# A change to a kernel

A Trainium2 kernel in Tile. Each change is traced through the code before it is run; then its result is given, and at the end why.

## The kernel

This version passes the check below. Parts that the changes do not touch are left out, as marked.

~~~python
import math
from contextlib import ExitStack
import numpy as np
import concourse.bacc as bacc
import concourse.bass as bass
import concourse.tile as tile
from concourse import mybir
from concourse.bass_utils import run_bass_kernel_spmd
F32 = mybir.dt.float32
AF = mybir.ActivationFunctionType
ALU = mybir.AluOpType
AX = mybir.AxisListType
PSUM = bass.MemoryType.PSUM
DRAM = bass.MemoryType.DRAM
P = 128
B = 4
HH = 56
TOK = HH * HH
NB = 448
NBLK = TOK // NB
# ... lines 21 to 25 left out
def bc(ap, axis, n):
    ap = ap.unsqueeze(axis)
    shape = list(ap.shape)
    shape[axis] = n
    return ap.to_broadcast(shape)
def blk(j):
    return slice(j * NB, (j + 1) * NB)
class Env:
    pass
# ... lines 35 to 62 left out
        flat = a.reshape(len(a), -1)
# ... lines 64 to 71 left out
    for n, shape, c in places:
# ... lines 73 to 81 left out
    k.nident = pool.tile([P, P], F32, name="c_nident")
    nc.vector.tensor_scalar_mul(k.nident, k.ident, -1.0)
    k.ones = pool.tile([P, P], F32, name="c_ones")
# ... lines 85 to 89 left out
    k.ones_px = pool.tile([P, P], F32, name="c_ones_px")
    nc.vector.memset(k.ones_px, 1.0 / (HH * P))
    k.eps = pool.tile([P, 1], F32, name="c_eps")
# ... lines 93 to 114 left out
def load_weights(k, pool, I, prefix, w=None, only=None, but=(), queue=None):
# ... lines 116 to 127 left out
    st = pool.tile([P, NBLK, 6], F32, tag=tag + "st", name="gn_st")
    for j in range(NBLK):
        nc.vector.bn_stats(st[:, j, :], xt[:, blk(j)])
    mv = pool.tile([P, 2], F32, tag=tag + "mv", name="gn_mv")
    nc.vector.bn_aggr(mv, st.rearrange("p a b -> p (a b)"))
    ps = psum.tile([P, 512], F32, tag="mm", name="gn_ps")
    nc.tensor.matmul(ps[:, 0:1], k.g4, mv[:, 0:1], start=True, stop=True)
    mr = pool.tile([P, 2], F32, tag=tag + "mr", name="gn_mr")
# ... lines 136 to 149 left out
    for j0 in range(0, NBLK, 4):
        js = list(range(j0, min(j0 + 4, NBLK)))
        n = 32 * len(js)
        pv = psum.tile([P, 512], F32, tag="acc", name="ln_pv")
# ... lines 154 to 157 left out
            sq = pool.tile([P, NB], F32, tag="sq", name="ln_sq", bufs=2)
# ... lines 159 to 170 left out
        k.nc.scalar.activation(out, ps, AF.Identity, bias=bias)
    else:
        k.nc.vector.tensor_scalar_add(out, ps, bias)
def copy(k, i, out, ps):
    if i % 2:
        k.nc.scalar.copy(out, ps)
    else:
        k.nc.vector.tensor_copy(out, ps)
def window_attention(k, w, xw, xf):
    nc, tc = k.nc, k.tc
    scale = 1.0 / math.sqrt(32.0)
    with ExitStack() as es:
        big = es.enter_context(tc.tile_pool(name="w_big", bufs=1))
        wk = es.enter_context(tc.tile_pool(name="w_wk", bufs=2))
        ps_s = es.enter_context(tc.tile_pool(name="w_ps_s", bufs=1, space=PSUM))
        psum = es.enter_context(tc.tile_pool(name="w_ps", bufs=2, space=PSUM))
        mr = group_norm_stats(k, wk, psum, xw, "g")
# ... lines 188 to 242 left out
    scale = 1.0 / math.sqrt(32.0)
# ... lines 244 to 249 left out
        big = es.enter_context(tc.tile_pool(name="w_big", bufs=1))
        wk = es.enter_context(tc.tile_pool(name="w_wk", bufs=2))
        psum = es.enter_context(tc.tile_pool(name="w_ps", bufs=2, space=PSUM))
        es.enter_context(tc.manual_schedule(engines={mybir.EngineType.PE, mybir.EngineType.Activation,
                                                     mybir.EngineType.DVE}))
# ... lines 255 to 269 left out
        scores, values, outs, columns = {}, {}, {}, {}
        def bank():
            return psum.tile([P, 512], F32, tag="mm", name="w_mm", bufs=4)
# ... lines 273 to 339 left out
    scale = 1.0 / math.sqrt(32.0)
    with ExitStack() as es:
        big = es.enter_context(tc.tile_pool(name="a_big", bufs=1))
        wk = es.enter_context(tc.tile_pool(name="a_wk", bufs=3))
        psum = es.enter_context(tc.tile_pool(name="a_ps", bufs=2, space=PSUM))
# ... lines 345 to 362 left out
        for c0 in range(0, NKC, 4):
# ... lines 364 to 414 left out
def fast_attention(k, w, xf):
    nc, tc = k.nc, k.tc
    scale = 1.0 / math.sqrt(32.0)
    heads = [slice(32 * h, 32 * h + 32) for h in range(4)]
    half = (slice(0, 64), slice(64, 128))
    with ExitStack() as es:
        big = es.enter_context(tc.tile_pool(name="f_big", bufs=1))
# ... lines 422 to 426 left out
        with tc.tile_pool(name="f_ln", bufs=2) as lk, tc.tile_pool(name="f_ps0", bufs=2, space=PSUM) as psum, \
# ... lines 428 to 454 left out
        wk = es.enter_context(tc.tile_pool(name="f_wk", bufs=2))
        ps = es.enter_context(tc.tile_pool(name="f_ps", bufs=1, space=PSUM))
        oT = big.tile([P, TOK], F32, name="f_oT")
        late = []
        n = 0
        def bank(turn):
            return ps.tile([P, (4, 3)[turn], 512], F32, tag="s%d" % turn, name="f_s%d" % turn)
        def slots(j, c):
            s = (96 * j + 4 * c) % RING
            return ring[:, s:s + 4, :]
        def sums(j, c, acc):
            if 0 < c < SUMMED:
                nc.vector.tensor_add(acc, slots(j, 0) if c == 1 else acc, slots(j, c))
# ... lines 468 to 493 left out
        with tc.manual_schedule(engines={mybir.EngineType.PE}):
# ... lines 495 to 533 left out
    nc.tensor.matmul(centred, k.centre, src, start=True, stop=True)
    squares[j] = pool.tile([P, centred.shape[1]], F32, tag="sq", name="n_sq")
    nc.scalar.activation(squares[j], centred, AF.Square)
def inverse_deviation(k, pool, psum, squares, bufs=2):
    nc = k.nc
    n = squares.shape[1]
    pv = psum.tile([P, 512], F32, tag="v", name="n_pv")
# ... lines 541 to 545 left out
def attention_bias(k, w, pool):
    nc = k.nc
    with k.tc.tile_pool(name="b_ps", bufs=1, space=PSUM) as psum:
        ps = psum.tile([P, 512], F32, name="b_p")
# ... lines 550 to 558 left out
        for i, (n, bias) in enumerate((("bvo", w.bo), ("fbq", w.bq), ("fbk", w.bk), ("fbv", w.bv))):
# ... lines 560 to 569 left out
    st = wk.tile([P, NBLK, 6], F32, name="i_st")
# ... lines 571 to 573 left out
    mv = wk.tile([P, 2], F32, name="i_mv")
    nc.vector.bn_aggr(mv, st.rearrange("p a b -> p (a b)"))
    ps = psum.tile([P, 512], F32, tag="mm", name="i_ps")
    nc.tensor.matmul(ps[:, 0:1], k.g4, mv[:, 0:1], start=True, stop=True)
    yield
    mr = k.mr[:, b, :]
# ... lines 580 to 588 left out
    sq = wk.tile([P, TOK], F32, name="i_sq")
    nc.scalar.activation(sq, x, AF.Square, bias=t[:, 0:1], scale=mr[:, 1:2])
    k.squares[b] = sq
    yield
def input_norms(k, x, pool, wk, psum, between):
    nc = k.nc
    k.mr = pool.tile([P, B, 2], F32, name="mr0")
    k.longest = pool.tile([1, 1], F32, name="longest")
    k.squares = {}
    tops = wk.tile([P, NBLK], F32, name="i_tops", bufs=1)
    banks = {}
    def measure(b):
        sq = k.squares.pop(b)
        for j in range(NBLK):
            n = NBLK * b + j
            q = n % 4
            if q == 0:
                banks[n // 4] = psum.tile([P, 512], F32, tag="i_len", name="i_len", bufs=3)
# ... lines 607 to 610 left out
    steps = [norm_steps(k, x[b], b, wk, psum) for b in range(B)]
    for _ in range(NBLK + 1):
# ... lines 613 to 622 left out
    for _ in between:
# ... lines 624 to 627 left out
    pt = psum.tile([P, 512], F32, tag="i_len", name="i_pt", bufs=3)
    nc.tensor.matmul(pt[0:1, :P], top, k.ident, start=True, stop=True)
    nc.vector.tensor_reduce(k.longest, pt[0:1, :P], AX.X, ALU.max)
def score_bounds(k, w, bounds, wk, psum, limits=(76.0, 64.0)):
    nc = k.nc
    ps = psum.tile([1, 2, 2, 2, P], F32, tag="z_p", name="z_p", bufs=1)
    for layer in range(2):
        for i, (wt, bias) in enumerate(((w.wq, w.bq), (w.wk, w.bk))):
            sq = wk.tile([P, P], F32, name="z_sq", bufs=4)
# ... lines 637 to 647 left out
        both = wk.tile([1, 2, 2, P], F32, name="z_both")
# ... lines 649 to 654 left out
        both, limit = bounds[layer]
# ... lines 656 to 673 left out
def mlp(k, w, xf, xw, x1, st):
    nc, tc = k.nc, k.tc
    N = 8 * WIN
    with ExitStack() as es:
        big = es.enter_context(tc.tile_pool(name="m_big", bufs=1))
        wk = es.enter_context(tc.tile_pool(name="m_wk", bufs=2))
        psum = es.enter_context(tc.tile_pool(name="m_ps", bufs=2, space=PSUM))
# ... lines 681 to 689 left out
        es.enter_context(tc.manual_schedule(engines={mybir.EngineType.PE}))
        squares = {}
# ... lines 692 to 700 left out
        for wi, ts in enumerate(parts):
# ... lines 702 to 719 left out
def edge_layer(k, w, x1, st):
# ... lines 721 to 724 left out
    with ExitStack() as es:
        big = es.enter_context(tc.tile_pool(name="e_big", bufs=1))
        wk = es.enter_context(tc.tile_pool(name="e_wk", bufs=2))
        psum = es.enter_context(tc.tile_pool(name="e_ps", bufs=2, space=PSUM))
        def bank():
            return psum.tile([P, 512], F32, tag="mm", name="e_mm")
        mr = group_norm_factors(k, wk, bank, st)
# ... lines 732 to 763 left out
        with tc.manual_schedule(engines={mybir.EngineType.PE, mybir.EngineType.Activation, mybir.EngineType.DVE}):
# ... lines 765 to 768 left out
            for j in range(NBLK):
# ... lines 770 to 772 left out
                at = {"d": 0, "p": nd}
# ... lines 774 to 797 left out
                sums = wk.tile([P, 4, NB], F32, name="e_sums")
# ... lines 799 to 817 left out
RS = np.r_[0:14, 40:56]
# ... lines 819 to 822 left out
def l2_constants():
# ... lines 824 to 843 left out
    def stacked(m):
        o = np.zeros((2, 64) + m.shape[2:])
        o[:, :56] = np.moveaxis(m, 1, 0)
        return o.reshape((P,) + m.shape[2:])
    c["fs"] = np.stack([stacked(pad(fh(RS, v)).transpose(0, 2, 1, 3).reshape(56, 2, P))
                        for v in (s, s * math.sqrt(2))], 1)
    fr = [stacked(pad(fh(RR, v))[:, 0]) for v in (s * math.sqrt(2), s)]
    c["fr"] = np.stack([fr[0], fr[1] @ sym], 1)
    v = fh(np.arange(56), 1.0 / NPIX)
    c["fx"] = stacked(v[:, 0])
    c["fv"] = np.concatenate([v, np.zeros((8,) + v.shape[1:]), v, np.zeros((8,) + v.shape[1:])])
    t = 2 * np.pi * np.outer(np.arange(56), h) / 56
# ... lines 856 to 863 stand in the diff
            m[:, 30 * ri + n] = (2 * (0 < r < 14), r not in (40, 41), 0 < r < 14, 0.5)
            if r == 42:
                m[:, 30 * ri + n] = (ri == 0, 1, 1, 1)
    c["qm"] = m.reshape(P, 4)
    m = np.zeros((2, 4, 16, 5))
    for ri in range(2):
        for n, r in enumerate((12, 13, 40, 41)):
            m[ri, n, :] = (r < 14, 0, r >= 40, 1, 2 * ri - 1)
            m[ri, n, 0, 0] *= 2
            m[ri, n, 0, 3] = 0.5
    c["qm4"] = m.reshape(P, 5)
    return {n: np.ascontiguousarray(v, f) for n, v in c.items()}
def l2_host(i):
# ... lines 877 to 900 left out
    at = [list(RS).index(r) for r in (12, 13, 40, 41)]
# ... lines 902 to 926 left out
    pv = np.stack([g["wPs"][0], g["wVs"][:, 0]])
# ... lines 928 to 943 left out
def normed_images(k, w, st, b, pools, x2d, xad, ready):
    nc = k.nc
    wk, psum = pools
    def tiny(name):
        return wk.tile([P, HH], F32, name="s_" + name)
# ... lines 949 to 962 left out
    mv = wk.tile([P, 2], F32, name="s_mv")
    nc.vector.bn_aggr(mv, rows.rearrange("p a b -> p (a b)"))
    ps = psum.tile([P, 512], F32, tag="t", name="s_pt")
    nc.tensor.matmul(ps[:, 0:1], k.g4, mv[:, 0:1], start=True, stop=True)
    half = [rows[:, :, i] for i in range(6)]
    mean, sq, d = tiny("mean"), tiny("sq"), tiny("d")
# ... lines 969 to 974 left out
    mr = wk.tile([P, 2], F32, name="s_mr")
# ... lines 976 to 1007 left out
    wk, psum = pools
    z = wk.tile([P, 33, 2 * HH], F32, name="s_z")
    xf = x.rearrange("p t h -> p (t h)")
    for t0 in range(0, HH, 14):
        ps = psum.tile([P, 512], F32, tag="row", name="s_pr")
# ... lines 1013 to 1021 left out
    for c0, c1, v in C_BLOCKS_S:
        ps = psum.tile([P, 512], F32, tag="acc", name="s_ps")
# ... lines 1024 to 1029 left out
    for ri in range(2):
# ... lines 1031 to 1033 left out
        ps = psum.tile([P, 512], F32, tag="acc", name="s_pr2")
        for i, (c0, c1, v) in enumerate(blocks):
# ... lines 1036 to 1038 left out
        for i, (c0, c1, v) in enumerate(blocks):
# ... lines 1040 to 1043 left out
    for c0 in range(0, 32, 4):
        ps = psum.tile([P, 512], F32, tag="acc", name="s_px")
# ... lines 1046 to 1050 left out
def spectra(k, w, st, x2d, xad):
# ... lines 1052 to 1055 left out
    with ExitStack() as es:
        wk = es.enter_context(tc.tile_pool(name="s_wk", bufs=2))
        psum = es.enter_context(tc.tile_pool(name="s_ps", bufs=3, space=PSUM))
        tiny = es.enter_context(tc.tile_pool(name="s_pt", bufs=1, space=PSUM))
        es.enter_context(tc.manual_schedule(engines={mybir.EngineType.PE, mybir.EngineType.Activation,
                                                     mybir.EngineType.DVE}))
# ... lines 1062 to 1064 left out
        for _ in norms[0]:
# ... lines 1066 to 1072 left out
def value_weights(k, I, w, dd):
    nc, tc = k.nc, k.tc
    with ExitStack() as es:
        wk = es.enter_context(tc.tile_pool(name="d_wk", bufs=1))
        load_weights(k, wk, I, "w2_", w, ("V", "Vrev", "P"))
        half = wk.tile([32, 2, HH], F32, name="d_half")
# ... lines 1079 to 1093 left out
        for ri in range(2):
            flat = d[:, ri].rearrange("p c r -> p (c r)")
# ... lines 1096 to 1119 left out
def attention_weights(k, I, w, st):
    nc, tc = k.nc, k.tc
    with ExitStack() as es:
        big = es.enter_context(tc.tile_pool(name="q_big", bufs=1))
        wk = es.enter_context(tc.tile_pool(name="q_wk", bufs=2))
# ... lines 1125 to 1127 left out
        g4 = big.tile([P, 2, 1, HEADS], F32, name="q_g4")
        score_weights(nc, wk, w.qk4[:, :, 0].rearrange("p x r (c h) -> p x r c h", c=1), w.qk4[:, :, 1], w.qks, k.qm4, g4)
        nc.vector.tensor_scalar_mul(g4[:, 1], g4[:, 1], k.qm4[:, 4:5])
        T = big.tile([P, B, 64], F32, name="q_T")
# ... lines 1132 to 1138 left out
        pv = big.tile([112, 16], F32, name="q_pv")
# ... lines 1140 to 1142 left out
        with tc.tile_pool(name="q_ps0", bufs=2, space=PSUM) as psum:
# ... lines 1144 to 1154 left out
        with tc.tile_pool(name="q_ps", bufs=1, space=PSUM) as psum:
            for bp in range(2):
# ... lines 1157 to 1161 left out
                def add(u, x, rows, b2, start=False, stop=False):
# ... lines 1163 to 1197 left out
        with tc.tile_pool(name="q_ps1", bufs=2, space=PSUM) as psum:
            at = st.AT.rearrange("p (i f) b t -> p b i f t", f=2)
            for b in range(B):
                for i0 in range(0, 8, 4):
                    pt = psum.tile([P, 4, P], F32, name="q_pt")
# ... lines 1203 to 1219 left out
def attend(k, st, dd, xad, xm):
    nc, tc = k.nc, k.tc
    with ExitStack() as es:
        mk = es.enter_context(tc.tile_pool(name="x_wk", bufs=1))
        dk = es.enter_context(tc.tile_pool(name="u_dk", bufs=3))
        wk = es.enter_context(tc.tile_pool(name="u_wk", bufs=2))
        psum = es.enter_context(tc.tile_pool(name="u_ps", bufs=2, space=PSUM))
# ... lines 1227 to 1229 left out
        def prepare(turn):
            if turn == len(turns):
                return
            g, n, bp = turns[turn]
            cs = slice(8 * g, 8 * g + 8)
# ... lines 1235 to 1241 left out
            bs = slice(2 * bp, 2 * bp + 2)
# ... lines 1243 to 1251 left out
        es.enter_context(tc.manual_schedule(engines={mybir.EngineType.PE, mybir.EngineType.Activation}))
        prepare(0)
        for turn, (g, n, bp) in enumerate(turns):
            cs = slice(8 * g, 8 * g + 8)
            x, px = ready.pop(turn)
            po = psum.tile([P, 512], F32, tag="acc", name="u_po")
            left = 16
            for i in (0, 1) if bp == 0 else (1, 0):
# ... lines 1260 to 1272 left out
                if left == 8:
                    prepare(turn + 1)
                    next(mixing, None)
            pc = po[:, :NB].rearrange("p (c r) -> p c r", c=8)
            re, im = st.y[:, bp, cs, 0, :], st.y[:, bp, cs, 1, :]
            if n == 1:
                nc.scalar.copy(im, pc)
            elif n == 2:
                nc.scalar.activation(re, pc, AF.Copy, scale=-1.0)
            else:
                nc.vector.tensor_add(re, re, pc)
                nc.vector.tensor_add(im, im, pc)
def attended_rows(k, st, yd):
# ... lines 1286 to 1300 stand in the diff
    parts = [(bp, w0) for bp in range(2) for w0 in range(0, P, 16)]
    loaded = {}
    def load(u):
        if u < len(parts):
            bp, w0 = parts[u]
            loaded[u] = xs = wk.tile([P, 16, HH], F32, name="x_xs", bufs=2)
            for b2, o in enumerate(halves):
                nc.scalar.dma_start(xs[o], xad[2 * bp + b2, w0:w0 + 16].rearrange("w t h -> t w h"))
    def bank():
        return psum.tile([P, 2, 512], F32, name="x_po", bufs=1)
    load(0)
    load(1)
    pn = bank()
    n = wk.tile([P, 2, 2], F32, name="x_n", bufs=1)
    nc.vector.memset(n, 0.0)
    mix = wk.tile([P, 2, HH], F32, name="x_mix", bufs=1)
    for b2, o in enumerate(halves):
        for bp in range(2):
            for i in range(2):
                nc.tensor.matmul(pn[o, 0, 2 * bp + i:2 * bp + i + 1], st.norm[0:1, 2 * bp + b2, i, :], k.ones[0:1, 0:1],
                                 start=True, stop=True)
        nc.vector.tensor_copy(n[o], pn[o, 0, :4].rearrange("p (b i) -> p b i", b=2))
    nc.vector.tensor_mul(mix, st.AbT, bc(n[:, :, 1], 2, HH))
    for o in halves:
        nc.vector.tensor_add(mix[o], mix[o], bc(k.ident[o, o], 1, 2))
    yield
# ... lines 1327 to 1335 stand in the diff
        po = bank()
        for i in range(2):
            for b2, o in enumerate(halves):
                nc.tensor.matmul(po[64 * i:64 * i + HH, b2, :NB], mix[o, bp, :],
# ... lines 1340 to 1342 left out
        for i, o in enumerate(halves):
            nc.scalar.copy(ev[o].rearrange("p b w h -> p b (w h)"), po[o, :, :NB])
            for b2 in range(2):
                w2 = w0 + 8 * i
                nc.scalar.dma_start(xm[2 * bp + b2, w2:w2 + 8].rearrange("w t h -> t w h"), ev[o, b2])
CONV_WEIGHTS = ("M0", "M0rev", "M1", "M1rev", "ms", "nb")
def conv_weights(k, w, pool):
    nc = k.nc
    for m, rev in ((w.M0, w.M0rev), (w.M1, w.M1rev)):
        nc.vector.tensor_add(m[:, 0, 0:1], m[:, 0, 0:1], rev[:, 0:1])
        nc.vector.tensor_sub(m[:, 1, 0:1], m[:, 1, 0:1], rev[:, 1:2])
        nc.vector.tensor_scalar_mul(m[:, :, 0], m[:, :, 0], 0.5)
        nc.vector.tensor_scalar_mul(m[:, :, 1:], m[:, :, 1:], math.sqrt(2.0))
    inv = 1.0 / math.sqrt(HH + HH - 2)
    nc.vector.tensor_scalar_mul(w.W, w.W, inv)
# ... lines 1358 to 1573 stand in the diff
    nc.vector.bn_aggr(mv, st.rearrange("p a b -> p (a b)"))
    ps = bank()
    nc.tensor.matmul(ps[:, 0:1], k.g4, mv[:, 0:1], start=True, stop=True)
    mr = pool.tile([P, 2], F32, tag="mr", name="gf_mr")
    nc.vector.tensor_copy(mr[:, 0:1], ps[:, 0:1])
    t = pool.tile([P, 1], F32, tag="gt", name="gf_t")
    nc.vector.tensor_sub(t, mv[:, 0:1], mr[:, 0:1])
    nc.vector.tensor_mul(t, t, t)
    nc.vector.tensor_add(t, t, mv[:, 1:2])
    ps = bank()
    nc.tensor.matmul(ps[:, 0:1], k.g4, t, start=True, stop=True)
# ... lines 1585 to 1602 stand in the diff
    nc, tc = k.nc, k.tc
    with ExitStack() as es:
        cp = es.enter_context(tc.tile_pool(name="const", bufs=1))
# ... lines 1606 to 1612 stand in the diff
        x1w = x1p.tile([P, HH + 1, HH], F32, name="x1")
        x1 = x1w[:, :HH, :]
        dd = dp.tile([3, 4, 2, 16, NB], F32, name="dd")
        l2p = es.enter_context(tc.tile_pool(name="l2", bufs=1))
        with tc.tile_pool(name="w01", bufs=1) as wp, tc.tile_pool(name="io", bufs=1) as io:
            xw = io.tile([P, TOK], F32, name="xw")
            with ExitStack() as pre:
                xs = pre.enter_context(tc.tile_pool(name="i_x", bufs=B - 1))
                x = [xw] + [xs.tile([P, TOK], F32, name="i_x") for _ in range(B - 1)]
                w0, w1, w2 = Env(), Env(), Env()
                owners = (("const_", k), ("in_w0_", w0), ("in_w1_", w1), ("in_w2_", w2))
# ... lines 1624 to 1654 left out
            with tc.If(small_scores > 0) as small:
                for b in range(B):
                    first_layers(lambda *a: fast_windows(*a, k.mr[:, b, :]), fast_attention, I["x"][b], x2d[b],
                                 loaded=b == 0)
            with small.Else():
                with tc.For_i(0, B, 1) as b:
                    first_layers(window_attention, global_attention, I["x"][bass.ds(b, 1)].rearrange("b p t -> (b p) t"),
                                 x2d[bass.ds(b, 1)].rearrange("b p l n -> (b p) l n"))
        l3p = es.enter_context(tc.tile_pool(name="l3", bufs=1))
        load_weights(k, l3p, I, "w3_", w2)
        load_weights(k, l3p, I, "w2_", w2, only=CONV_WEIGHTS)
        st = Env()
# ... lines 1667 to 1673 stand in the diff
            with tc.tile_pool(name="sp", bufs=1) as sp:
                st.S = sp.tile([P, 2, 16, 64], F32, name="S")
                st.iS = sp.tile([P, 2, 16, 64], F32, name="iS")
                st.R = sp.tile([P, 2, 17, 64], F32, name="R")
                st.apart = dp.tile([8, 16, B, 64], F32, name="apart")
                spectra(k, w2, st, x2d, xad)
                x1s.close()
                value_weights(k, I, w2, dd)
                attention_weights(k, I, w2, st)
            ys = ExitStack()
            rp = ys.enter_context(tc.tile_pool(name="y", bufs=1, side="right"))
            st.y = rp.tile([P, 2, 32, 2, HH], F32, name="y")
            attend(k, st, dd, xad, xm)
        attended_rows(k, st, yd)
        ys.close()
        conv_weights(k, w2, l2p)
        outputs(k, w2, st, x2d, xm, yd, out)
def kernel(**inputs):
    i = {n: np.asarray(v) for n, v in inputs.items()}
    arrays = {"in_x": window_order(i["x"])}
    for host in (l0_host, l1_host, l2_host, l3_host):
        arrays.update({"in_" + n: v for n, v in host(i).items()})
# ... lines 1696 to 1699 left out
    aps = {n: nc.dram_tensor(n, a.shape, mybir.dt.from_np(a.dtype), kind="ExternalInput").ap() for n, a in arrays.items()}
    out = nc.dram_tensor("out", (B, P, HH, HH), F32, kind="ExternalOutput").ap()
    with tile.TileContext(nc) as tc:
        k = Env()
# ... lines 1704 to 1708 left out
~~~

## The check

Each version is built for the chip and then run in the instruction-level simulator with its race detector on. The run must end, and the outputs must be finite and agree with the reference within bounds. A version can fail by a data race, a semaphore race, a deadlock, NaN or inf, wrong values, a read of memory that it has not written, or a refusal by the build. The simulator fills memory that was never written with NaN and refuses most reads of bytes that still belong to an earlier tile. Tile gives a tile its slot at its first write; tiles of one tag take their slots in the order in which the code first writes them, while other ready work may be reordered; a deadlock over slots is found when the kernel is built.

## Change 1, to the kernel above

~~~diff
--- before.py
+++ after.py
@@ -856,8 +856,8 @@
     c["gh"] = np.stack([np.concatenate([np.cos(t), -np.sin(t)]), np.concatenate([np.sin(t), np.cos(t)])], 1)
     a = 2 * np.pi * np.outer(np.arange(32), w) / 128
     ck = np.where(np.arange(32) == 0, 1.0, 2.0)[:, None]
-    c["gw"] = np.concatenate([ck * np.cos(a), -ck * np.sin(a)] * 2)
-    c["gv"] = np.concatenate([ck ** 0.5 * np.cos(a), -ck ** 0.5 * np.sin(a)] * 2)
+    c["gw"] = np.concatenate([np.stack([ck * np.cos(a), -ck * np.sin(a)], 1)] * 4)
+    c["gv"] = np.concatenate([np.stack([ck ** 0.5 * np.cos(a), -ck ** 0.5 * np.sin(a)], 1)] * 4)
     m = np.zeros((2, 64, 4))
     for ri in range(2):
         for n, r in enumerate(RS):
@@ -1286,15 +1286,15 @@
     nc, tc = k.nc, k.tc
     with tc.tile_pool(name="r_wk", bufs=1) as wk, tc.tile_pool(name="r_ps", bufs=4, space=PSUM) as psum:
         for bp in range(2):
-            yr = wk.tile([112, 2, 2, 32, 28], F32, name="r_y")
+            yr = wk.tile([112, 2, HH, 32], F32, name="r_y")
             for c0 in range(0, 32, 4):
                 pt = psum.tile([P, 4, P], F32, name="r_pt")
                 for i in range(4):
                     nc.tensor.transpose(pt[:112, i, :], st.y[:, bp, c0 + i].rearrange("p i r -> p (i r)"), k.ident)
                 for b2 in range(2):
-                    copy(k, b2, yr[:, b2, :, c0:c0 + 4, :],
-                         pt[:112, :, 64 * b2:64 * b2 + HH].rearrange("p c (t q) -> p q c t", q=2))
-            nc.sync.dma_start(yd[2 * bp:2 * bp + 2].rearrange("b p q c t -> p b q c t"), yr)
+                    copy(k, b2, yr[:, b2, :, c0:c0 + 4],
+                         pt[:112, :, 64 * b2:64 * b2 + HH].rearrange("p c t -> p t c"))
+            nc.sync.dma_start(yd[2 * bp:2 * bp + 2].rearrange("b p t c -> p b t c"), yr)
 def mix_images(k, st, wk, psum, xad, xm):
     nc = k.nc
     halves = (slice(0, HH), slice(64, 64 + HH))
@@ -1327,9 +1327,8 @@
     pm = bank()
     for b2, o in enumerate(halves):
         for bp in range(2):
-            nc.tensor.matmul(pm[0:1, b2, bp * HH:(bp + 1) * HH].rearrange("p (q t) -> p q t", q=2), n[o, bp, 0:1],
-                             mix[o, bp, :].rearrange("p (t q) -> p q t", q=2), start=True, stop=True)
-        nc.vector.tensor_scalar_mul(st.dc[:, b2::2], pm[0:1, b2, :2 * HH].rearrange("p (b q t) -> p b q t", b=2, q=2), -1.0)
+            nc.tensor.matmul(pm[0:1, b2, bp * HH:(bp + 1) * HH], n[o, bp, 0:1], mix[o, bp, :], start=True, stop=True)
+        nc.vector.tensor_scalar_mul(st.dc[:, b2::2], pm[0:1, b2, :2 * HH].rearrange("p (b t) -> p b t", b=2), -1.0)
     for u, (bp, w0) in enumerate(parts):
         yield
         xs = loaded.pop(u)
@@ -1358,216 +1357,327 @@
     w.Wr = pool.tile([P, 3, P], F32, name="Wr")
     nc.vector.tensor_scalar_mul(w.Wr, w.W, -1.0)
     nc.vector.tensor_add(w.Wr[:, 1, :], w.Wr[:, 1, :], k.ident)
-    w.bs = pool.tile([P, 1], F32, name="bs")
+    t = pool.tile([P, 10], F32, name="factors")
+    w.bs, w.bg, w.bo, w.nms, w.g12, w.g12m, w.g123, w.c1, w.ec1, w.gg = (t[:, i:i + 1] for i in range(10))
     nc.vector.tensor_scalar_mul(w.bs, w.b, inv * (HH + HH - 1))
-    w.bg = pool.tile([P, 1], F32, name="bg")
     nc.vector.tensor_mul(w.bg, w.nb[:, 2:3], w.ms[:, 0:1])
     nc.vector.tensor_add(w.bg, w.bg, w.nb[:, 3:4])
     nc.vector.tensor_add(w.bg, w.bg, w.ms[:, 1:2])
-    w.bo = pool.tile([P, 1], F32, name="bo")
     nc.vector.tensor_add(w.bo, w.nb[:, 1:2], w.nb[:, 5:6])
-    w.nms = pool.tile([P, 1], F32, name="nms")
     nc.vector.tensor_scalar_mul(w.nms, w.ms[:, 2:3], -1.0)
-def sample_output(k, w, st, b, pools, x2d, xm, yd, out):
+    nc.vector.tensor_mul(w.g12, w.ng[:, 1:2], w.ng[:, 2:3])
+    nc.vector.tensor_mul(w.g12m, w.g12, w.ms[:, 0:1])
+    nc.vector.tensor_mul(w.g123, w.g12, w.ng[:, 3:4])
+    nc.vector.tensor_mul(w.c1, w.ng[:, 1:2], w.ng[:, 1:2])
+    nc.vector.tensor_scalar_add(w.c1, w.c1, 1e-5)
+    nc.vector.tensor_scalar_mul(w.ec1, w.c1, 1e-5)
+    nc.vector.tensor_mul(w.gg, w.g12, w.g12)
+    w.eps2 = pool.tile([P, 1], F32, name="eps2")
+    nc.vector.memset(w.eps2, 1e-10)
+def half_sample(k, w, st, b, half, whole, pools, x2d, xm, yd):
     nc = k.nc
-    big, wk, psum = pools
-    def flat(t):
-        return t.rearrange("p t h -> p (t h)")
+    wk, psum = pools
+    T, G = HH // 2, HH // 8
+    t0 = T * half
     def bank():
-        return psum.tile([P, 512], F32, tag="b", name="o_b")
+        return psum.tile([P, 512], F32, tag="b", name="o_b", bufs=2)
     def banks():
         return psum.tile([P, 2, 512], F32, tag="d", name="o_d", bufs=3)
-    def by_parity(t):
-        return t.rearrange("p (t q) -> p q t", q=2) if len(t.shape) == 2 else t.rearrange("p (t q) h -> p q t h", q=2)
-    def factor(var, gain, name):
-        r = wk.tile([P, HH], F32, tag=name, name="o_" + name)
-        nc.scalar.activation(r, var, AF.Sqrt, bias=k.eps)
-        nc.vector.reciprocal(r, r)
-        nc.vector.tensor_scalar_mul(r, r, gain)
-        return r
-    def square_sums(s2, j, t):
-        sq = wk.tile([P, 14, HH], F32, tag="sq", name="o_sq")
-        nc.scalar.activation(sq, t, AF.Square)
-        nc.vector.tensor_reduce(s2[:, 14 * j:14 * j + 14], sq, AX.X, ALU.add)
-    def over_w(s2):
-        ps = bank()
-        nc.tensor.matmul(ps[:, :HH], k.ones_px, s2, start=True, stop=True)
-        return ps[:, :HH]
-    def images(y, mat):
-        for j in range(4):
-            pv = bank()
-            for i in range(7):
-                for q in range(2):
-                    for ri in range(2):
-                        o = 64 * q + 32 * ri
-                        nc.tensor.matmul(pv[o:o + 32, i * HH:(i + 1) * HH], y[:, q, :, 7 * j + i], k.gh[:, ri, :],
-                                         start=True, stop=True)
-            v = wk.tile([P, 7 * HH], F32, tag="v", name="o_v")
-            nc.scalar.copy(v, pv[:, :7 * HH])
-            pd = banks()
-            for q in range(2):
-                o = slice(64 * q, 64 * q + 64)
-                nc.tensor.matmul(pd[:, q, :7 * HH], mat[o], v[o], start=True, stop=True)
-            yield j, slice(14 * j, 14 * j + 14), pd[:, :, :7 * HH].rearrange("p q (t h) -> p q t h", t=7)
-    def spectrum(src):
-        z = big.tile([P, 2, 32, 28], F32, tag="z", name="o_z")
-        for i, t0 in enumerate(range(0, 28, 8)):
-            n = min(8, 28 - t0)
-            ps = bank()
-            for t in range(n):
-                nc.tensor.matmul(ps[:, t * 64:(t + 1) * 64].rearrange("p (r c) -> p r c", r=2),
-                                 src[:, 2 * (t0 + t):2 * (t0 + t) + 2, :].rearrange("p t h -> p (t h)"),
-                                 k.fw[:, :, :32], start=True, stop=True)
-            nc.scalar.copy(z.rearrange("p r c t -> p (r c) t")[:, :, t0:t0 + n],
-                           ps[:, :n * 64].rearrange("p (t f) -> p f t", t=n))
+    def tile_of(shape, tag, bufs=2):
+        return wk.tile(shape, F32, tag=tag, name="o_" + tag, bufs=bufs)
+    def padded(tag):
+        t = tile_of([P, T, 64], tag, 4)
+        nc.gpsimd.memset(t[:, :, HH:], 0.0)
+        return t, t[:, :, :HH]
+    def slots(x, i):
+        return x.rearrange("p (g s) h -> p s g h", s=4)[:, 2 * i:2 * i + 2]
+    def over_h(y):
+        pv = banks()
+        for g in range(G):
+            nc.tensor.matmul(pv[:, g // 4, g % 4 * 112:g % 4 * 112 + 112],
+                             y[:, 4 * g:4 * g + 4, :].rearrange("p t c -> p (t c)"),
+                             k.gh.rearrange("p r h -> p (r h)"), start=True, stop=True)
+        return pv
+    def over_c(v, mat):
+        pd = banks(), banks()
+        for ri in range(2):
+            for s in range(4):
+                o = slice(32 * s, 32 * s + 32)
+                nc.tensor.matmul(pd[s // 2][:, s % 2, :G * HH].rearrange("p (g h) -> p g h", g=G), mat[o, ri, :],
+                                 v[o, :, ri, :], start=(ri == 0), stop=(ri == 1))
+        return [p[:, :, :G * HH].rearrange("p s (g h) -> p s g h", g=G) for p in pd]
+    def scaled(pv, f):
+        v = tile_of([P, G, 2, HH], "v", 3)
+        for g in range(G):
+            nc.scalar.activation(v[:, g].rearrange("p r h -> p (r h)"), pv[:, g // 4, g % 4 * 112:g % 4 * 112 + 112],
+                                 AF.Identity, scale=f[:, g:g + 1])
+        return v
+    def over_w(src):
+        ps = banks()
+        for t in range(T // 2):
+            nc.tensor.matmul(ps[:, t // 7, t % 7 * 64:t % 7 * 64 + 64].rearrange("p (r c) -> p r c", r=2),
+                             src[:, 2 * t:2 * t + 2, :].rearrange("p t h -> p (t h)"), k.fw[:, :, :32],
+                             start=True, stop=True)
+        z = tile_of([P, T // 2, 2, 32], "z")
+        nc.scalar.copy(z.rearrange("p t r c -> p (t r c)").rearrange("p (b x) -> p b x", b=2), ps[:, :, :NB])
         return z
     def weighted(z, m, dc=None):
-        y = big.tile([112, 2, 32, 28], F32, tag="y", name="o_y", bufs=3)
-        s2 = wk.tile([112, 2, 2, 28], F32, tag="s2y", name="o_s2y")
+        ts = []
+        for x in range(2):
+            pd = banks()
+            for ri in range(2):
+                for q in range(2):
+                    o = slice(64 * q, 64 * q + HH)
+                    nc.tensor.matmul(pd[:112, q, :NB].rearrange("p (t c) -> p t c", c=32), k.fv[o, x, ri, :], z[o, :, ri, :],
+                                     start=(ri == 0), stop=(ri == 1))
+            t = tile_of([112, T, 32], "t%d" % x)
+            p4 = pd[:112, :, :NB].rearrange("p q (t c) -> p q t c", c=32)
+            nc.vector.tensor_mul(t.rearrange("p (t q) c -> p q t c", q=2), p4, bc(bc(m[:, x, :], 1, 2), 2, T // 2))
+            if dc is not None and x == 0:
+                nc.vector.tensor_scalar_mul(dc.rearrange("p (t q) -> p q t", q=2), p4[0:1, :, :, 0], w.nms[0:1])
+            ts.append(t)
+        y = tile_of([112, T, 32], "y", 4)
+        nc.gpsimd.tensor_add(y, ts[0], ts[1])
+        return y, ts[1]
+    def sums(lhsT, sq):
+        n = sq.shape[2]
+        ps = bank()
+        for s in range(4):
+            nc.tensor.matmul(ps[32 * s:32 * s + 32, :G * n].rearrange("p (g x) -> p g x", g=G), lhsT[:, :32],
+                             sq[:, s::4, :], start=True, stop=True)
+        return ps[:, :G * n].rearrange("p (g x) -> p g x", g=G)
+    def reduced(ps, name):
+        r = tile_of([P, G], name, 4)
+        nc.vector.tensor_reduce(r, ps, AX.X, ALU.add)
+        return r
+    def root(out, var, bias=None, scale=None):
+        if scale is None:
+            nc.scalar.activation(out, var, AF.Sqrt, bias=bias)
+        else:
+            nc.scalar.activation(out, var, AF.Sqrt, bias=bias, scale=scale)
+    def everywhere(f):
+        n = f.shape[1]
+        ps = bank()
+        for s in range(4):
+            nc.tensor.matmul(ps[:, s * n * G:(s + 1) * n * G], k.ones[32 * s:32 * s + 1, :],
+                             f[32 * s:32 * s + 1].rearrange("p x g -> p (x g)"), start=True, stop=True)
+        return ps[:, :4 * n * G].rearrange("p (s x g) -> p s x g", s=4, x=n)
+    def by_image(ps, name, gain):
+        f = tile_of([P, T], name, 4)
+        nc.vector.tensor_scalar_mul(f.rearrange("p (g s) -> p s g", s=4), ps, gain)
+        return f
+    def squares(x_):
+        sq = tile_of([P, T, HH], "sq")
         for i in range(2):
-            cs = slice(16 * i, 16 * i + 16)
-            ts = []
-            for x in range(2):
-                pd = banks()
-                for ri in range(2):
-                    for q in range(2):
-                        o = slice(64 * q, 64 * q + HH)
-                        nc.tensor.matmul(pd[:112, q, :NB], k.fv[o, x, ri, :], z[o, ri, cs, :].rearrange("p c t -> p (c t)"),
-                                         start=(ri == 0), stop=(ri == 1))
-                t = wk.tile([112, 2, 16, 28], F32, tag="t%d" % x, name="o_t")
-                p4 = pd[:112, :, :NB].rearrange("p q (c t) -> p q c t", c=16)
-                nc.vector.tensor_mul(t, p4, bc(bc(m[:, x, cs], 1, 2), 3, 28))
-                if dc is not None and i == 0 and x == 0:
-                    nc.vector.tensor_scalar_mul(dc, pd[0:1, :, 0:28], w.nms[0:1])
-                ts.append(t)
-            nc.gpsimd.tensor_add(y[:, :, cs, :], ts[0], ts[1])
-            nc.scalar.activation(ts[1], y[:, :, cs, :], AF.Square)
-            nc.vector.tensor_reduce(s2[:, i], ts[1].rearrange("p q c t -> p q t c"), AX.X, ALU.add)
-        ps = bank()
-        for i in range(2):
-            nc.tensor.matmul(by_parity(ps[:, :HH]), k.ones[:112, :], s2[:, i], start=(i == 0), stop=(i == 1))
-        return y, ps[:, :HH]
-    def scale(y, f):
-        nc.vector.tensor_mul(y, y, bc(by_parity(f[:112]), 2, 32))
-    x = big.tile([P, HH, HH], F32, tag="x", name="o_x")
-    nc.sync.dma_start(x, x2d[b])
-    a = big.tile([P, HH + 2, HH], F32, tag="a", name="o_a")
-    a0 = a[:, 0:HH, :]
-    nc.sync.dma_start(a0, xm[b])
-    y = big.tile([112, 2, 32, 28], F32, tag="y", name="o_yh", bufs=3)
-    nc.sync.dma_start(y, yd[b])
-    nc.vector.tensor_copy(y[0:1, :, 0, :], st.dc[:, b])
-    yield
-    att = big.tile([P, HH, 64], F32, tag="t", name="o_att")
-    nc.gpsimd.memset(att[:, :, HH:], 0.0)
-    att_ = att[:, :, :HH]
-    s2 = wk.tile([P, HH], F32, tag="s2", name="o_s2")
-    for j, ts, pd in images(y, k.gw):
-        nc.vector.tensor_add(by_parity(att_[:, ts]), by_parity(a0[:, ts]), pd)
-        square_sums(s2, j, att_[:, ts])
-        if j == 1:
-            yield
-    var = wk.tile([P, HH], F32, tag="var", name="o_var")
-    nc.vector.tensor_copy(var, over_w(s2))
-    yield
-    f1 = factor(var, w.ng[:, 1:2], "f1")
-    f2 = wk.tile([P, HH], F32, tag="f2", name="o_f2")
-    nc.vector.tensor_mul(f2, f1, f1)
-    nc.vector.tensor_mul(f2, f2, var)
-    f2 = factor(f2, w.ng[:, 2:3], "f2")
-    nc.vector.tensor_mul(f2, f2, f1)
-    z = spectrum(att)
-    yield
-    y, var = weighted(z, w.M0)
-    fs = wk.tile([P, HH], F32, tag="fs", name="o_fs")
-    nc.vector.tensor_scalar_mul(fs, f2, w.ms[:, 0:1])
-    nc.vector.tensor_mul(a0, att_, bc(fs, 2, HH))
-    yield
-    f3 = wk.tile([P, HH], F32, tag="f3", name="o_f3")
-    nc.vector.tensor_mul(f3, f2, f2)
-    nc.vector.tensor_mul(f3, f3, var)
-    f3 = factor(f3, w.ng[:, 3:4], "f3")
-    nc.vector.tensor_mul(f3, f3, f2)
-    scale(y, f3)
+            nc.scalar.activation(slots(sq, i), slots(x_, i), AF.Square)
+        return sq
+    a = tile_of([P, T, HH], "a", 4)
+    nc.sync.dma_start(a, xm[b][:, t0:t0 + T, :])
+    y = tile_of([112, T, 32], "y", 4)
+    nc.sync.dma_start(y, yd[b][:, t0:t0 + T, :])
+    yield
+    nc.scalar.copy(y[0:1, :, 0], st.dc[:, b, t0:t0 + T])
+    yield
+    pv = over_h(y)
+    v = tile_of([P, G, 2, HH], "v", 3)
+    vf = v.rearrange("p g r h -> p (g r h)")
+    nc.scalar.copy(vf[:, :NB], pv[:, 0, :NB])
+    nc.scalar.copy(vf[:, NB:], pv[:, 1, :3 * 112])
+    yield
+    att, att_ = padded("t")
+    for i, pd in enumerate(over_c(v, k.gw)):
+        nc.vector.tensor_add(slots(att_, i), slots(a, i), pd)
+    yield
+    sq = squares(att_)
+    z = over_w(att)
+    yield
+    var = reduced(sums(k.ones_px, sq), "s1")
+    y, sq = weighted(z, w.M0)
+    r = tile_of([P, 2, G], "r")
+    root(r[:, 0], var, k.eps)
+    root(r[:, 1], var, w.eps2, w.c1)
+    e = tile_of([P, G], "e")
+    nc.vector.tensor_scalar(e, var, w.ec1, 1e-15, ALU.mult, ALU.add)
+    yield
+    nc.vector.reciprocal(r, r)
+    nc.scalar.activation(sq, y, AF.Square)
+    if not half:
+        whole.x = tile_of([P, HH + 2, HH], "x", 3)
+        whole.gs = tile_of([P, 8, 6], "gs", 3)
+        whole.nl = tile_of([P, HH], "nl", 3)
+        whole.na = tile_of([P, 2, HH], "na", 3)
+        nc.gpsimd.memset(whole.x[:, 0, :], 0.0)
+        nc.gpsimd.memset(whole.x[:, HH + 1, :], 0.0)
+        nc.sync.dma_start(whole.x[:, 1:HH + 1, :], x2d[b])
+    x = whole.x[:, 1 + t0:1 + t0 + T, :]
+    yield
+    ps = everywhere(r)
+    f1 = by_image(ps[:, :, 0], "f1", w.ng[:, 1:2])
+    fs = by_image(ps[:, :, 1], "fs", w.g12m)
+    var = reduced(sums(k.ones[:112], sq), "s2")
+    f = tile_of([P, G], "f")
+    nc.vector.scalar_tensor_tensor(f, var, w.gg, e, ALU.mult, ALU.add)
+    yield
+    nc.gpsimd.tensor_mul(a, att_, bc(fs, 2, HH))
+    root(f, f, 0.0)
+    pv = over_h(y)
+    yield
+    nc.vector.reciprocal(f, f)
+    nc.vector.tensor_scalar_mul(f, f, w.g123)
+    v = scaled(pv, f)
     nc.gpsimd.tensor_mul(att_, att_, bc(f1, 2, HH))
+    yield
+    for i, pd in enumerate(over_c(v, k.gv)):
+        nc.vector.tensor_add(slots(a, i), slots(a, i), pd)
+    nc.scalar.activation(x, x, AF.Identity, bias=w.bo)
+    yield
     nc.gpsimd.tensor_add(x, x, att_)
-    yield
-    g = big.tile([P, HH, 64], F32, tag="t", name="o_g")
-    nc.gpsimd.memset(g[:, :, HH:], 0.0)
-    g_ = g[:, :, :HH]
-    for j, ts, pd in images(y, k.gv):
-        nc.vector.tensor_add(by_parity(a0[:, ts]), by_parity(a0[:, ts]), pd)
-        nc.scalar.activation(g_[:, ts], a0[:, ts], AF.Gelu, bias=w.bg)
-        if j == 1:
-            yield
-    yield
-    z = spectrum(g)
-    yield
-    dc = wk.tile([1, 2, 28], F32, tag="dc", name="o_dc")
-    y, var = weighted(z, w.M1, dc)
-    yield
-    f4 = factor(var, w.ng[:, 4:5], "f4")
-    scale(y, f4)
-    nc.vector.tensor_copy(y[0:1, :, 0, :], dc)
-    yield
-    s2 = wk.tile([P, HH], F32, tag="s2", name="o_s3")
-    for j, ts, pd in images(y, k.gv):
-        for q in range(2):
-            nc.vector.scalar_tensor_tensor(by_parity(a0[:, ts])[:, q], by_parity(g_[:, ts])[:, q], w.ms[:, 2:3], pd[:, q],
-                                           ALU.mult, ALU.add)
-        square_sums(s2, j, a0[:, ts])
-        if j == 1:
-            yield
-    f5 = factor(over_w(s2), w.ng[:, 5:6], "f5")
-    yield
-    gs = wk.tile([P, NBLK, 6], F32, tag="gs", name="o_gs")
-    for j in range(NBLK):
-        tj = a0[:, 8 * j:8 * j + 8, :]
-        nc.gpsimd.tensor_mul(tj, tj, bc(f5[:, 8 * j:8 * j + 8], 2, HH))
-        nc.vector.scalar_tensor_tensor(flat(x)[:, blk(j)], flat(a0)[:, blk(j)], w.bo, flat(x)[:, blk(j)], ALU.add, ALU.add)
-        nc.vector.bn_stats(gs[:, j, :], flat(x)[:, blk(j)])
-    yield
-    mr = group_norm_factors(k, wk, bank, gs)
-    nc.vector.tensor_mul(mr[:, 0:1], mr[:, 0:1], mr[:, 1:2])
-    nc.vector.tensor_scalar_mul(mr[:, 0:1], mr[:, 0:1], -1.0)
-    nc.gpsimd.memset(a[:, 0, :], 0.0)
-    nc.gpsimd.memset(a[:, HH + 1, :], 0.0)
-    n = a[:, 1:HH + 1, :]
-    nc.scalar.activation(n, x, AF.Identity, bias=mr[:, 0:1], scale=mr[:, 1:2])
-    nl = wk.tile([P, HH + 2], F32, tag="nl", name="o_nl")
-    nc.vector.tensor_reduce(nl, a, AX.X, ALU.add)
-    na = wk.tile([P, 3, HH], F32, tag="na", name="o_na")
-    nc.vector.tensor_reduce(na[:, 1, :], n.rearrange("p l a -> p a l"), AX.X, ALU.add)
-    nc.vector.tensor_sub(na[:, 0, :], na[:, 1, :], n[:, HH - 1, :])
-    nc.vector.tensor_sub(na[:, 2, :], na[:, 1, :], n[:, 0, :])
+    g, g_ = padded("t")
+    for i in range(2):
+        nc.scalar.activation(slots(g_, i), slots(a, i), AF.Gelu, bias=w.bg)
+    yield
+    z = over_w(g)
+    yield
+    dc = tile_of([1, T], "dc")
+    y, sq = weighted(z, w.M1, dc)
+    yield
+    nc.scalar.activation(sq, y, AF.Square)
+    yield
+    f = reduced(sums(k.ones[:112], sq), "s3")
+    ps = bank()
+    for s in range(4):
+        nc.tensor.matmul(ps[32 * s:32 * s + 32, :G], k.ident[0:1, :32], dc[:, s::4], start=True, stop=True)
+    dcs = tile_of([P, G], "dcs")
+    nc.vector.tensor_copy(dcs, ps[:, :G])
+    root(f, f, k.eps)
+    yield
+    nc.vector.reciprocal(f, f)
+    nc.vector.tensor_scalar_mul(f, f, w.ng[:, 4:5])
+    v = scaled(over_h(y), f)
+    nc.gpsimd.tensor_add(v[:, :, 0, :], v[:, :, 0, :], bc(dcs, 2, HH))
+    yield
+    yield
+    for i, pd in enumerate(over_c(v, k.gv)):
+        for u in range(2):
+            nc.vector.scalar_tensor_tensor(slots(a, i)[:, u], slots(g_, i)[:, u], w.ms[:, 2:3], pd[:, u], ALU.mult, ALU.add)
+    yield
+    sq = squares(a)
+    yield
+    r = reduced(sums(k.ones_px, sq), "s4")
+    root(r, r, k.eps)
+    yield
+    nc.vector.reciprocal(r, r)
+    f5 = by_image(everywhere(r.unsqueeze(1))[:, :, 0], "f5", w.ng[:, 5:6])
+    nc.gpsimd.tensor_mul(a, a, bc(f5, 2, HH))
+    yield
+    nc.gpsimd.tensor_add(x, x, a)
+    yield
+    for i in range(4):
+        nc.vector.bn_stats(whole.gs[:, 4 * half + i, :], x[:, 7 * i:7 * i + 7, :].rearrange("p t h -> p (t h)"))
+    nc.vector.tensor_reduce(whole.nl[:, t0:t0 + T], x, AX.X, ALU.add)
+    nc.vector.tensor_reduce(whole.na[:, half], x.rearrange("p l a -> p a l"), AX.X, ALU.add)
+    yield
+def last_layer(k, w, b, whole, pools, out):
+    nc = k.nc
+    wk, psum = pools
+    x = whole.x
+    flat = x.rearrange("p l a -> p (l a)")
+    def bank():
+        return psum.tile([P, 512], F32, tag="b", name="o_b", bufs=2)
+    def banks():
+        return psum.tile([P, 2, 512], F32, tag="d", name="o_d", bufs=3)
+    def tile_of(shape, tag, bufs=2):
+        return wk.tile(shape, F32, tag=tag, name="o_" + tag, bufs=bufs)
+    mv = tile_of([P, 2], "mv")
+    nc.vector.bn_aggr(mv, whole.gs.rearrange("p a b -> p (a b)"))
+    ps = bank()
+    nc.tensor.matmul(ps[:, 0:1], k.g4, mv[:, 0:1], start=True, stop=True)
+    pn = ps[:, 8:8 + 3 * HH].rearrange("p (t a) -> p t a", t=3)
+    for t, edge in enumerate((HH, None, 1)):
+        nc.tensor.matmul(pn[:, t, :], k.ident, whole.na[:, 0, :], start=True, stop=False)
+        nc.tensor.matmul(pn[:, t, :], k.ident, whole.na[:, 1, :], start=False, stop=(edge is None))
+        if edge is not None:
+            nc.tensor.matmul(pn[:, t, :], k.nident, x[:, edge, :], start=False, stop=True)
+    yield
+    f = tile_of([P, 8], "lf")
+    m, d, v, r, c, c55, c56, kb = (f[:, i:i + 1] for i in range(8))
+    nc.vector.tensor_copy(m, ps[:, 0:1])
+    nc.vector.tensor_scalar(d, mv[:, 0:1], m, None, ALU.subtract)
+    nc.vector.tensor_scalar(v, d, d, mv[:, 1:2], ALU.mult, ALU.add)
+    pv = bank()
+    nc.tensor.matmul(pv[:, 0:1], k.g4, v, start=True, stop=True)
+    nc.scalar.activation(r, pv[:, 0:1], AF.Sqrt, bias=k.eps)
+    nl = tile_of([P, HH + 2], "nlp")
+    nc.vector.memset(nl[:, 0:1], 0.0)
+    nc.vector.memset(nl[:, HH + 1:], 0.0)
+    yield
+    nc.vector.reciprocal(r, r)
+    nc.vector.tensor_scalar(c, m, r, -1.0, ALU.mult, ALU.mult)
+    nc.vector.tensor_scalar_mul(c55, c, HH - 1.0)
+    nc.vector.tensor_scalar_mul(c56, c, float(HH))
+    nc.vector.tensor_scalar(nl[:, 1:HH + 1], whole.nl, r, c55, ALU.mult, ALU.add)
+    na = tile_of([P, 3, HH], "nap")
+    nc.vector.tensor_scalar(na[:, 0::2, :], pn[:, 0::2, :], r, c55, ALU.mult, ALU.add)
+    nc.vector.tensor_scalar(na[:, 1, :], pn[:, 1, :], r, c56, ALU.mult, ALU.add)
+    wr = tile_of([P, 3, P], "wr")
+    nc.vector.tensor_scalar_mul(wr, w.Wr, r)
+    nc.vector.tensor_scalar(kb, c, w.bs, None, ALU.add)
+    yield
     ps = bank()
     for t in range(3):
-        nc.tensor.matmul(ps[:, 0:HH], w.W[:, t, :], nl[:, t:t + HH], start=(t == 0), stop=(t == 2))
+        nc.tensor.matmul(ps[:, :HH], w.W[:, t, :], nl[:, t:t + HH], start=(t == 0), stop=(t == 2))
     for t in range(3):
         nc.tensor.matmul(ps[:, HH:2 * HH], w.W[:, t, :], na[:, t, :], start=(t == 0), stop=(t == 2))
-    s12 = wk.tile([P, 2, HH], F32, tag="s12", name="o_s12")
-    nc.vector.tensor_scalar_add(s12[:, 0, :], ps[:, 0:HH], w.bs)
+    s12 = tile_of([P, 2, HH], "s12")
+    nc.vector.tensor_scalar(s12[:, 0, :], ps[:, :HH], kb, None, ALU.add)
     nc.vector.tensor_copy(s12[:, 1, :], ps[:, HH:2 * HH])
-    o = big.tile([P, HH, HH], F32, tag="t", name="o_o")
-    nc.gpsimd.tensor_add(o, bc(s12[:, 0, :], 2, HH), bc(s12[:, 1, :], 1, HH))
-    yield
-    for j0 in range(0, NBLK, 2):
-        m = min(2, NBLK - j0)
-        pd = banks()
-        for i in range(m):
-            for t in range(3):
-                at = (j0 + i) * NB + t * HH
-                nc.tensor.matmul(pd[:, i, :NB], w.Wr[:, t, :], flat(a)[:, at:at + NB], start=(t == 0), stop=(t == 2))
-        js = slice(j0 * NB, (j0 + m) * NB)
-        oj = flat(o)[:, js]
-        o2 = oj.rearrange("p (i x) -> p i x", i=m)
-        nc.vector.tensor_add(o2, o2, pd[:, :m, :NB])
-        nc.scalar.activation(oj, oj, AF.Relu)
-        nc.gpsimd.tensor_add(oj, oj, flat(x)[:, js])
-        nc.sync.dma_start(out[b].rearrange("p l a -> p (l a)")[:, js], oj)
-        if j0 == 2:
-            yield
-    yield
+    pieces = [(j, min(16, HH - j)) for j in range(0, HH, 16)]
+    state = {}
+    for i in range(len(pieces) + 3):
+        yield
+        if i < len(pieces):
+            j, n = pieces[i]
+            pd = banks()
+            for u in range(n // 8):
+                for t in range(3):
+                    at = (j + 8 * u + t) * HH
+                    nc.tensor.matmul(pd[:, u, :NB], wr[:, t, :], flat[:, at:at + NB], start=(t == 0), stop=(t == 2))
+            o = tile_of([P, 16, HH], "o", 4)[:, :n]
+            nc.gpsimd.tensor_add(o, bc(s12[:, 0, j:j + n], 2, HH), bc(s12[:, 1, :], 1, n))
+            state[i] = o, pd[:, :n // 8, :NB]
+        if i - 1 in state:
+            o, pd = state[i - 1]
+            o2 = o.rearrange("p (u l) a -> p u (l a)", l=8)
+            nc.vector.tensor_add(o2, o2, pd)
+        if i - 2 in state:
+            o = state[i - 2][0]
+            nc.scalar.activation(o, o, AF.Relu)
+        if i - 3 in state:
+            o, (j, n) = state[i - 3][0], pieces[i - 3]
+            nc.gpsimd.tensor_add(o, o, x[:, 1 + j:1 + j + n, :])
+            nc.sync.dma_start(out[b][:, j:j + n, :], o)
+def outputs(k, w, st, x2d, xm, yd, out):
+    tc = k.tc
+    with ExitStack() as es:
+        pools = [es.enter_context(tc.tile_pool(name="o_wk", bufs=2)),
+                 es.enter_context(tc.tile_pool(name="o_ps", bufs=2, space=PSUM))]
+        es.enter_context(tc.manual_schedule(engines={mybir.EngineType.PE, mybir.EngineType.Activation,
+                                                      mybir.EngineType.DVE, mybir.EngineType.Pool}))
+        wholes = [Env() for _ in range(B)]
+        waiting = [(b, half) for b in range(B) for half in range(2)]
+        turn, live = 0, []
+        while waiting or live:
+            if waiting and turn % 7 == 0:
+                b, half = waiting.pop(0)
+                live.append((b, half, half_sample(k, w, st, b, half, wholes[b], pools, x2d, xm, yd)))
+            left = []
+            for b, half, steps in live:
+                if next(steps, 0) is None:
+                    left.append((b, half, steps))
+                elif half == 1:
+                    left.append((b, 2, last_layer(k, w, b, wholes[b], pools, out)))
+            live = left
+            turn += 1
 def group_norm_factors(k, pool, bank, st):
     nc = k.nc
     mv = pool.tile([P, 2], F32, tag="mv", name="gf_mv")
@@ -1585,18 +1695,6 @@
     nc.scalar.activation(t, ps[:, 0:1], AF.Sqrt, bias=k.eps)
     nc.vector.reciprocal(mr[:, 1:2], t)
     return mr
-def outputs(k, w, st, x2d, xm, yd, out):
-    tc = k.tc
-    with ExitStack() as es:
-        pools = [es.enter_context(tc.tile_pool(name=n, bufs=2)) for n in ("o_big", "o_wk")]
-        pools.append(es.enter_context(tc.tile_pool(name="o_ps", bufs=2, space=PSUM)))
-        samples = [sample_output(k, w, st, b, pools, x2d, xm, yd, out) for b in range(B)]
-        turn, live = 0, []
-        while samples or live:
-            if samples and turn % 10 == 0:
-                live.append(samples.pop(0))
-            live = [g for g in live if next(g, 0) is None]
-            turn += 1
 def l3_host(i):
     return {"w3_W": i["L3_conv_W"][:, :, :, 0].transpose(1, 2, 0), "w3_b": i["L3_conv_b"].reshape(P, 1)}
 def build(k, packs, I, out):
@@ -1606,7 +1704,7 @@
         dp = es.enter_context(tc.tile_pool(name="dram", bufs=1, space=DRAM))
         x2d = dp.tile([B, P, HH, HH], F32, name="x2d")
         xad = dp.tile([B, P, HH, HH], F32, name="xad")
-        yd = dp.tile([B, 112, 2, 32, 28], F32, name="yd")
+        yd = dp.tile([B, 112, HH, 32], F32, name="yd")
         xm = dp.tile([B, P, HH, HH], F32, name="xm")
         x1s = ExitStack()
         x1p = x1s.enter_context(tc.tile_pool(name="x1p", bufs=1, side="right"))
@@ -1667,7 +1765,7 @@
         st.x1, st.last = x1w, B - 1
         st.norm = l3p.tile([P, B, 2, HH], F32, name="norm")
         st.AbT = l3p.tile([P, 2, HH], F32, name="AbT")
-        st.dc = l3p.tile([1, B, 2, 28], F32, name="dc")
+        st.dc = l3p.tile([1, B, HH], F32, name="dc")
         with tc.tile_pool(name="xh", bufs=1) as xp:
             st.xh = xp.tile([112, B, 2, 32, HH], F32, name="xh")
             st.AT = xp.tile([112, 16, B, 64], F32, name="AT")
~~~

### Trace

1. Hunks in order.
- `gw`, `gv`: shape goes from [128,128] to [128,2,128], four stacked copies of 32 rows.
- `attended_rows`: `yr` and `yd` become [.,HH,32], order (t, c).
- `mix_images`: the parity views of `pm` and `st.dc` are removed.
- `conv_weights`: a [P,10] `factors` tile and `eps2` are added; `w.ng` is now read here.
- `half_sample`, `last_layer`: new generators, which `outputs` runs under `manual_schedule` on PE, ACT, DVE and Pool. PSUM tags are "b" (bufs 2) and "d" (2 banks, bufs 3). SBUF tags include a, y, t (4), v, x, gs, nl, na (3), and z, t0, t1, sq, r, e, f (2).
- `yd` and `st.dc` shapes follow.

2. PSUM space. 2 + 3×2 = 8 banks, which equals the limit and fits.

3. SBUF, bytes per partition in `o_wk`: t 4×7168 = 28672; a 4×6272 = 25088; y 4×3584 = 14336; v 3×3136 = 9408; z, t0, t1 3×7168 = 21504; sq 12544; x 3×12992 = 38976; o 14336; small tiles and wr about 12 KiB. The sum is about 177 KB. The removed pools held x 25088, a 25984, t 28672, y 21504, z 14336, sq 6272, t0/t1 14336, v 3136, about 142 KB. The constant, l2 and l3 pools are not printed, so the total cannot be formed. The growth of 35 KB is an open risk against about 208 KiB.

4. Row tiles and banks. The Trainium skill, "PSUM — Partial Sum Buffer", says different row tiles may not write one bank at the same time, and two such writes of one tiling mode into one bank and quadrant collide. Each matmul group of `half_sample` is tested against that.
- `over_c`: row tile `s` writes `pd[s // 2][:, s % 2]`, one bank per row tile. Both `ri` of one bank come from the same row tile. Closed.
- `weighted`: `q` selects rows 0 or 64 and bank `q`. Closed.
- `sums` and the `dcs` matmuls: operands start at partition 0 every time; outputs are `ps[32 * s:32 * s + 32]`, column tiles on disjoint quadrants. Allowed.
- `over_h`, `over_w`: operands start at partition 0 every time, so a single row tile.

5. `everywhere`. One `ps = bank()` is taken, then
`nc.tensor.matmul(ps[:, s * n * G:(s + 1) * n * G], k.ones[32 * s:32 * s + 1, :], f[32 * s:32 * s + 1]...)`.
With n = 2, G = 7: s = 0 reads partition 0 and writes columns 0..13; s = 1 partition 32, columns 14..27; s = 2 partition 64, columns 28..41; s = 3 partition 96, columns 42..55. All outputs cover 128 partitions of the same bank.
The Trainium skill, "TensorE: Matmul & The Clock Gate", says the row of the tile position is the operands' start partition, and that matmuls on distinct row groups run concurrently. So these are four row tiles writing one bank on all four quadrants.
Does anything separate them? The four are consecutive in the loop, with no reader between them and disjoint columns. `manual_schedule` fixes issue order only, and two TensorE instructions get only queue order from Tile. Start order does not prevent overlap. At 14 columns, and at 7 in the later call `everywhere(r.unsqueeze(1))`, the size is above the 4 columns at which the collision error was measured. No line closes this: it is a PSUM bank conflict. The printed `mix_images` matmuls into `pm[0:1, b2, ...]` and `po[.., b2, ..]` use a bank per row half, as this loop does not.

6. Slots across the interleave. A half has about 24 segments and a new one starts every 7 turns. Numbering segments from 0, y is taken at 0, 5 and 15, t at 3 and 12, v at 2, 9 and 18.
- "y": live spans are 0–2, 5–8, 15–18. With ages 7 apart, for example 1, 8, 15, three are live; 4 slots suffice.
- "t": att spans 3–12 and g 12–20. Ages 5, 12, 19 give 1+2+1 = 4 live, with 4 slots. It is exact but fits.
- "a": spans 0–22, and ages 0, 7, 14, 21 give 4 of 4.
- "t1": the first spans 5–7 (`sq` is read by `sums`), the second 15–17. With offsets of 7 the turns are 5–7, 12–14, 15–17, 19–21, 22–24; 2 slots hold.
- "d": `pv` from segment 8 is held into segment 9. `last_layer` holds a `pd` for one turn. In a turn where one half is at 8, a newer one is at 1 (no PSUM) and an older at 15 (two `banks()`, each read at once). Next turn the oldest run first: 16 takes none, 9 reads `pv`, 2 takes one. With `last_layer` holding two during a piece, plus `pv`, three are used; its older `pd` is read in its own segment before 15 allocates. This is tight, and no cycle was found.
- "b": `last_layer` holds `ps` (with `pn`) for three segments and takes `pv` too. The others take "b" and read it in the same segment. `pv` is read by ACT in its segment, so one slot keeps rotating if slots come from a free pool. A possible deadlock here was not shown.

7. Written bytes. `over_h` writes 4×112 = 448 columns in bank 0 and 336 in bank 1; the copies read `:NB` and `:3 * 112`. `over_w` writes 7×64 = 448 per bank. `padded` zeroes columns 56..63. `whole.x` rows 0 and 57 are memset at half 0, and half 1 first touches `whole` seven turns later. The last `flat` read starts at (48+2)×56 = 2800 and ends at 3248 = 58×56, in bounds. The loading of `w.ng` is left out.

8. Accumulation in `last_layer`. The groups `pn[:, t]` run one after another in a bank, each closed before the next `start=True`; only bits are cleared, so the data of `ps[:, 0:1]` stays.

9. Values. Does `nl` need `c56`? The row sum of `r·x + c` is `r·Σ + 56c`, but `c55` is used. The conv reads raw `x` through `wr = Wr·r`, so the missing constant is `Wr_t·c` on interior rows, equal to −W·c per valid tap plus c for the identity. Adding −W·c per valid row turns 56c into 55c, and `kb = c + bs` supplies the identity term. It is consistent. For `na`: t = 0 drops padded row 56, the last row, 55 terms; t = 2 drops row 1. Both match.

10. Weighing. The bank conflict of step 5 is present in every call of `everywhere`, first in segment 7 of the first half-sample. Space (step 3) and slot cycles (step 6) would be met earlier, at the build, but neither follows from the printed lines. The forecast is a failure by the PSUM bank conflict among the four row-tile matmuls.

Verdict before the run: it fails with a data race (chance of passing: 22 in 100).

### Result

The version failed with a data race.

~~~text
PsumBankConflict: PSUM bank conflict (core 0): PE WRITE(o_b_34162) and the earlier PE WRITE(o_b_34162) both use PSUM bank 7, partitions 0-31, and nothing orders them: the earlier instruction is PE instruction #16730 and engine PE is only synchronized with PE instructions through #16729. PSUM collision: two Tensor Engine matmuls from different row tiles (stationary operands at SBUF partitions 0 and 32, tiling mode 32x128) write the same PSUM bank quadrant (partitions 0-127 and 0-127) without ordering. The PE array runs different row tiles of one tiling mode concurrently; on trn2 this is NRT error 1004 (PSUM_COLLISION) at 4 or more fp32 columns per matmul and silently wrong sums at 1-2 columns.
Prior Instruction I-34163 :  PE Matmult wait:S[DVE_49]>=2301 out=[dt.float32@o_b_34162_set:[[512, 128], [1, 14]]] in=[dt.float32@o_r_34148_set:[[14, 1], [1, 14]], dt.float32@c_ones_99_set:[[128, 1], [1, 128]]] start_tensor_calc=True stop_tensor_calc=True tile_size=(32, 128) tile_position=(0, 0) 
Current Instruction I-34164 :  PE Matmult out=[dt.float32@o_b_34162_set+14:[[512, 128], [1, 14]]] in=[dt.float32@o_r_34148_set+448:[[14, 1], [1, 14]], dt.float32@c_ones_99_set+4096:[[128, 1], [1, 128]]] start_tensor_calc=True stop_tensor_calc=True tile_size=(32, 128) tile_position=(32, 0) 
~~~

## Trying a fix

Step 5 found this. I-34163 and I-34164 are turns `s = 0` and `s = 1` of the loop in `everywhere`, with `n = 2`: 14 columns each, into bank 7, row tiles 0 and 32. A repair must leave one row tile writing that bank; masked contraction over all partitions supplies it.

~~~diff
--- before.py
+++ after.py
@@ -1459,7 +1459,7 @@
         n = f.shape[1]
         ps = bank()
-        for s in range(4):
-            nc.tensor.matmul(ps[:, s * n * G:(s + 1) * n * G], k.ones[32 * s:32 * s + 1, :],
-                             f[32 * s:32 * s + 1].rearrange("p x g -> p (x g)"), start=True, stop=True)
+        fm = tile_of([P, 4, n, G], "fm")
+        nc.vector.tensor_mul(fm, bc(f, 1, 4), bc(bc(k.ident[:, 0::32], 2, n), 3, G))
+        nc.tensor.matmul(ps[:, :4 * n * G], k.ones, fm.rearrange("p s x g -> p (s x g)"), start=True, stop=True)
         return ps[:, :4 * n * G].rearrange("p (s x g) -> p s x g", s=4, x=n)
     def by_image(ps, name, gain):
~~~

One 128-row matmul replaces four row tiles, so nothing in `everywhere` can collide with itself. Rows 0, 32, 64 and 96 of `k.ident` keep one value per column; the other rows add zero, because `sums` fills all partitions with finite values. The `fm` tag costs 224 data bytes per slot, two slots, and no PSUM. The 4-D broadcasts and later segments, not yet run, are the remaining risks. Chance of passing: 83 in 100.

The patched version passed the check.

The run confirms that the build, the race detector and the values accept one masked matmul in both calls of `everywhere`; the patched version was not run on a chip. It is a cure: with a single row tile, no second write is left to collide. The try's "must" is too strict: a wait between the four matmuls would also keep their writes apart. The lines that fill `k.ident` and `k.ones` are left out, so that they hold the identity and ones rests on their names and on the values that passed. It gives up the four-way row tiling and adds a DVE multiply and a small tile. No other printed place needs mending: `over_c` and `weighted` keep one bank per row tile.

## Why change 1 failed

The Trainium skill, "PSUM — Partial Sum Buffer", supplies the rule: unordered TensorE writes from different row tiles of one tiling mode to one bank and quadrant collide, disjoint columns included. It reports error 1004 from 4 fp32 columns, so the fault is expected on a chip too (not run). Before the change, `over_w` summed with the full `k.ones_px`, which left its result on all partitions through one row tile.

The trace in hindsight. The forecast was right, and step 5 decided it.

Step 3's "about 142 KB" and "growth of 35 KB" are false: its listed terms sum to 139328 bytes, and the small tiles of the old `o_wk`, which it left out, add about 8 KB, so the removed pools held about 147 KB and the growth is near 30 KB. Step 6 also miscounts the later segments: the third `y` and the second `t1` are taken at 13, not 15, `g` at 11, not 12, and the third `v` at 16, not 18. So `att` spans 3–11 and `g` 11–18, segment 15 takes no `banks()`, and segment 16 takes one in `over_h`; the spans and turn counts built on the wrong numbers are false, though the verdict did not rest on them.

The build went through, and the patched version ran to its end, which settles the space doubt of step 3 and the slot doubts of step 6. Steps 3 and 7 rested on left-out pools and the loading of `w.ng`.

When a change adds matmuls whose operands are sliced at different start partitions (0, 32, 64, 96), check whether those of one tiling mode share a PSUM bank and quadrant in their outputs with no wait or explicit drain between them; disjoint columns and PE issue order do not separate different row tiles of one tiling mode.
